# A change to a kernel

A Trainium2 kernel in raw Bass. Each change is traced through the code before it is run; then its result is given, and at the end why.

## The inputs

From the reference program:

~~~python
kernel_name = 'mk_decoder_preln_d1_seqx_r4_a886c4'
~~~

The reference program's inputs, by name, type and shape:

~~~text
x: float32 [4, 1024, 256]
ctx_1024: float32 [4, 77, 256]
L0_attn_WQ: float32 [256, 256]
L0_attn_WK: float32 [256, 256]
L0_attn_WO: float32 [256, 256]
L0_attn_Winv: float32 [256, 256]
L0_attn_U_b: float32 [256, 64]
L0_attn_V_b: float32 [256, 64]
L0_attn_W_b: float32 [256, 64]
L0_attn_bias_b: float32 [256]
L0_attn_U_t: float32 [256, 64]
L0_attn_V_t: float32 [256, 64]
L0_attn_W_t: float32 [256, 64]
L0_attn_X_t: float32 [256, 64]
L0_attn_bias_t: float32 [256]
L0_attn_alpha_bi: float32 []
L0_attn_alpha_tri: float32 []
L0_xattn_q_w: float32 [256, 256]
L0_xattn_k_w: float32 [256, 256]
L0_xattn_norm_w: float32 [256]
L0_xattn_gate_w: float32 [256, 256]
L0_xattn_gate_b: float32 [256]
L0_ffn_w_gate: float32 [704, 256]
L0_ffn_w_up: float32 [704, 256]
L0_ffn_w_down: float32 [256, 704]
~~~

## The kernel

This version passes the check below. Parts that the changes do not touch are left out, as marked.

~~~python
from contextlib import ExitStack
import concourse.bass as bass
from concourse import mybir
F32 = mybir.dt.float32
F32R = mybir.dt.float32r
BF16 = mybir.dt.bfloat16
I32 = mybir.dt.int32
ALU = mybir.AluOpType
ACT = mybir.ActivationFunctionType
AX = mybir.AxisListType
P = 128
LN_EPS = 1e-5
# ... lines 13 to 21 left out
def decoder_layer(nc, x, ctx_in, WQ, WK, WO, Winv, U_b, V_b, W_b, bias_b, U_t, V_t, W_t, X_t, bias_t,
                  alpha_bi, alpha_tri, q_w, k_w, norm_w, gate_w, gate_b, w_gate, w_up, w_down, out):
    B, S, D = x.shape
    C = ctx_in.shape[1]
    R = U_b.shape[1]
    I = w_gate.shape[0]
    KD = D // P
    TPB = S // P
    NT = B * TPB
    HALF = TPB // 2
    HTOK = HALF * P
    KI = -(-I // P)
    ILAST = I - (KI - 1) * P
# ... lines 35 to 37 left out
    CTX0 = P - C
    PAD = C % 2
    OWN = PAD + C
    SCALE = float(D) ** -0.5
    assert D == 2 * P and HTOK == 512 and R == 64 and CH <= 512 and C <= P and CH % QBLOCK == 0
# ... lines 43 to 48 left out
    with ExitStack() as ctx:
        def sb(name, shape, dt=F32):
            return ctx.enter_context(nc.sbuf_tensor(name, shape, dt))
        def sem(name):
            return ctx.enter_context(nc.semaphore(name))
        ident = sb("ident", [P, P])
# ... lines 55 to 70 left out
        ctx_rows = sb("ctx_rows", [C, B, D])
        out_w1 = sb("out_w1", [P, D])
        out_w2 = sb("out_w2", [R + 1, D])
        ctx_keys = sb("ctx_keys", [P, KD, B * C])
        X = sb("X", [P, NT, D])
# ... lines 76 to 111 left out
        RAW = 2 * KI * D + KD * I
        RPB = RAW // B
        RBLK = RPB // QBLOCK
        raw = early[:, :, :].rearrange("p a n -> p (a n)")
        wg_r = raw[:, 0:KI * D].rearrange("p (a n) -> p a n", a=KI)
        wu_r = raw[:, KI * D:2 * KI * D].rearrange("p (a n) -> p a n", a=KI)
        wd_r = raw[:, 2 * KI * D:RAW].rearrange("p (a n) -> p a n", a=KD)
        assert RAW <= 9 * KD * D and RPB % QBLOCK == 0 and RAW % B == 0
# ... lines 120 to 134 left out
        gwT_h, gwT_l = rooms(xq_parts, D, D)
        prob_flat = prob[:, :, :].rearrange("p a n -> p (a n)")
        vwb, ub2, inner, ut, vt, wt, xt, ut2, ctxT = rooms(prob_flat, 2 * R, 2 * R, 2 * R, R, R, R, R, R + 1, B * C)
        def over(t, *shape):
            size, f = 1, t
            for n_ in shape:
                size *= n_
            if len(t.shape) == 3:
                f = t[:, :, :].rearrange("p a n -> p (a n)")
            elif len(t.shape) == 4:
                f = t[:, :, :, :].rearrange("p a b n -> p (a b n)")
            f = f[:, 0:size]
            return f if len(shape) == 1 else f.rearrange("p (a n) -> p a n", a=shape[0])
        wdT = xn_sums[:, 0:KI * D].rearrange("p (a n) -> p a n", a=KI)
        sg, hh, hy = (over(prob, 3, I)[:, k, :] for k in range(3))
        hm, ht, hq = (over(probT, 3, I)[:, k, :] for k in range(3))
        xh0, xh1, xy, xm = (nrm[:, k, :] for k in range(4))
        xq = dmix_x[:, 2, :]
        xh = (xh0, xh1)
        hqT = over(th, KI, P)
        tri0 = xn_sums[0:R, 0:HTOK]
        pos = over(th, S).bitcast(I32)
        xs = sb("xs", [P, 4, XB])
        hs = sb("hs", [P, 5, HB])
# ... lines 159 to 165 stand in the diff
        prep_ev = sem("prep_ev")
        prep_v = sem("prep_v")
        s_st1, s_mv1, s_rs1, s_xn, s_t1, s_xnT = (sem(n) for n in ("st1", "mv1", "rs1", "xn_ready", "t1", "xnT_ready"))
        s_ve1 = sem("ve1")
        s_proj, s_used, s_z, s_tri0, s_tri = (sem(n) for n in ("proj", "proj_used", "zE_ready", "tri0_ready", "tri_ready"))
        s_y, s_x1, s_st2, s_mv2, s_fac, s_fc = (sem(n) for n in ("y_ready", "x1_ready", "st2_s", "mv2_s", "factors", "factor_steps"))
        s_n, s_hid, s_v, s_base, s_t2, s_nT, s_tt, s_tT = (sem(n) for n in ("n_ready", "hid_ready", "V_ready", "base_ready", "t2", "nT_ready", "tt", "tT_ready"))
        s_g, s_gz, s_th = (sem(n) for n in ("gate_ready", "gz_ready", "th_ready"))
        s_S, s_mx, s_nb, s_exp, s_pt, s_pT, s_pv = (sem(n) for n in ("logits", "max_s", "nbias_s", "exp_done", "pt", "pT_ready", "pv"))
        s_ri, s_d, s_e, s_x2, s_st3, s_mv3 = (sem(n) for n in ("ri", "dmix1", "dmix2", "x2_ready", "st3_s", "mv3_s"))
        s_r3 = sem("rstd3_ready")
        s_fillc, s_fillw, s_xr = sem("vector_consts"), sem("weight_steps"), sem("xr_ready")
        s_ag3 = sem("aggr3")
        s_pad, s_wsc, s_wy, s_wm, s_ws, s_wchain = (sem(n) for n in ("pad_cleared", "w_scales", "w_scaled", "w_rounder", "w_sum", "w_chain"))
        s_lo, s_neg, s_xy, s_hy = (sem(n) for n in ("xq_low_ready", "mean3_ready", "xy_ready", "hy_ready"))
        s_wlo = sem("w_low_ready")
        s_wq = sem("weights_quant")
        s_wt = sem("weights_turned")
        s_wT = sem("weights_ready")
        s_xh, s_xc, s_xq, s_t3, s_xqT = (sem(n) for n in ("xh_ready", "x_chain", "xq_ready", "t3", "xqT_ready"))
        s_gu, s_sg, s_h, s_hc, s_hm, s_ht, s_hr, s_hq = (sem(n) for n in ("gu", "silu", "h_ready", "h_chain", "hm_ready", "ht_ready", "hr_ready", "hq_ready"))
        s_xm, s_xa = sem("xm_ready"), sem("x_added")
        s_xnTl, s_nTl, s_tTl, s_ck, s_ckl = (sem(n) for n in ("xnT_low", "nT_low", "keys_low", "ctx_keys_high", "ctx_keys_low"))
        s_sh = sem("shift1_steps")
        s_th2, s_hqT, s_dn, s_y3, s_out = (sem(n) for n in ("hq_turned", "hqT_ready", "down", "y3_ready", "stored"))
        x_v = x.rearrange("b (t p) d -> b p t d", p=P)
        out_v = out.rearrange("b (t p) d -> (b t) p d", p=P)
        def rows(w):
            return w.rearrange("(j p) n -> p j n", p=P)
        block = ctx.enter_context(nc.Block())
        @block.sync
        def _(sp):
# ... lines 198 to 204 stand in the diff
                 (bb[:], bias_b.rearrange("(j p) -> p j", p=P)), (bt[:], bias_t.rearrange("(j p) -> p j", p=P)),
                 (alphas[:, 0:1], alpha_bi.broadcast_to([P, 1])), (alphas[:, 1:2], alpha_tri.broadcast_to([P, 1])))
            load(3, (qw, rows(q_w)), (kw, rows(k_w)), (gw, rows(gate_w)),
                 (norm_col[:], norm_w.rearrange("(j p) -> p j", p=P)),
                 (norm_row[:], norm_w.rearrange("(a n) -> a n", a=1).broadcast_to([P, D])),
# ... lines 210 to 217 stand in the diff
                     (dst[0:ILAST, KI - 1, :], src[(KI - 1) * P:I, :]))
            load(5, (wd_r, rows(w_down)))
            with sp.Fori(0, NT) as n:
                sp.wait_ge(s_y3, START + n + 1)
                sp.dma_start(out_v[n], X[:, n, :]).then_inc(s_out, 16)
            sp.wait_ge(s_out, 16 * NT)
        @block.gpsimd
        def _(pool):
            g = nc.gpsimd
            steps = [0]
            g.sem_inc(s_v, START)
            def after(ins):
                ins.then_inc(s_pc, 1)
                steps[0] += 1
                pool.wait_ge(s_pc, steps[0])
            after(g.memset(ident[:], 0.0))
            after(g.affine_select(out=ident[:], in_=ident[:], compare_op=ALU.not_equal, fill=1.0, base=0,
                                  pattern=[[-1, P]], channel_multiplier=1))
            after(g.tensor_copy(ident16[:], ident[:]))
            after(g.memset(causal[:], 0.0))
            after(g.affine_select(out=causal[:], in_=causal[:], compare_op=ALU.is_ge, fill=MASKED, base=0,
# ... lines 239 to 246 left out
            def rstd_half(q, h):
                c = slice(h * HALF, (h + 1) * HALF)
# ... lines 249 to 255 left out
            def factors_half(b, h):
                q = b * 2 + h
                c = slice(h * HALF, (h + 1) * HALF)
# ... lines 259 to 283 left out
            def base_half(b, h):
                q = b * 2 + h
                pool.wait_ge(s_hid, q + 1)
                for i in range(h * HALF, (h + 1) * HALF):
                    last = g.tensor_tensor(X[:, b * TPB + i, :], X[:, b * TPB + i, :], hid[:, i, :], ALU.add)
                last.then_inc(s_base, 1)
            def wait_apart(col, sem_, value):
                pool.wait_ge(sem_, value)
                g.tensor_tensor(pool_carrier[:, col:col + 1], powers[:, 0, 0:1], powers[:, 1, 0:1], ALU.add)
# ... lines 293 to 309 left out
            def rstd3_part(part):
                c = slice(0, NT - TPB) if part == 0 else slice(NT - TPB, NT)
# ... lines 312 to 315 left out
            def batch(b, more):
                if more:
                    rstd_half(b * 2 + 2, 0)
                base_half(b, 0)
                if more:
# ... lines 321 to 323 left out
                if not more:
                    rstd3_part(0)
                raw_scaled(b)
                if more:
                    factors_half(b + 1, 0)
                raw_rounded(b)
                if more:
# ... lines 331 to 338 left out
            with pool.Fori(0, B - 1) as b:
                batch(b, True)
            batch(B - 1, False)
# ... lines 342 to 369 left out
        def _(act):
# ... lines 371 to 373 left out
            def xnT_half(q, h):
                for j in range(2):
                    act.wait_ge(s_t1, q * 2 + (j + 1))
                    act.wait_ge(s_proj, q * 4)
                    a.activation(xnT_h[:, :, j * 2 * P:(j + 1) * 2 * P],
                                 ps[:, 6 + j, :].rearrange("p (k n) -> p k n", k=KD), ACT.Copy).then_inc(s_xnT, 1)
            def nT_pair(b, j):
                act.wait_ge(s_t2, START + b * 4 + (j + 1))
                a.activation(nT_h[:, :, j * 2 * P:(j + 1) * 2 * P],
                             ps[:, T2_BANK[j], :].rearrange("p (k n) -> p k n", k=KD), ACT.Copy).then_inc(s_nT, 1)
            def keys_half(b, h):
                for m in range(KD):
                    act.wait_ge(s_tt, b * 4 + (h * 2 + m + 1))
                    a.activation(keys_h[:, m, OWN + h * HTOK:OWN + (h + 1) * HTOK], ps[:, TT_BANK[h] + m, :],
                                 ACT.Copy).then_inc(s_tT, 1)
            def ctx_keys_batch(b):
                act.wait_ge(s_t2, START + b * 4 + 1)
                carry()
                a.activation(keys_h[:, :, PAD:OWN], ctx_keys[:, :, bass.ds(b * C, C)], ACT.Copy).then_inc(s_ck, 1)
            carried = [0]
            def carry():
                k = carried[0]
                a.activation(act_carrier[:, k:k + 1], powers[:, 0, 0:1], ACT.Copy)
                carried[0] += 1
            def xn_half(b, q, h):
                act.wait_ge(s_rs1, q + 1)
                act.wait_ge(s_t1, q * 2)
                act.wait_ge(s_tri, q)
                carry()
                for i in range(h * HALF, (h + 1) * HALF):
                    last = a.activation(xn[:, i % HALF, :], X[:, b * TPB + i, :], ACT.Identity,
                                        bias=shift1[:, i:i + 1], scale=rstd1[:, i:i + 1])
                last.then_inc(s_xn, 1)
            def hid_half(b, h):
# ... lines 408 to 412 left out
                for i in range(h * HALF, (h + 1) * HALF):
                    last = a.activation(hid[:, i, :], X[:, b * TPB + i, :], ACT.Identity, bias=sm[:, 9, i:i + 1],
# ... lines 415 to 427 left out
            def turn_tile(b, i):
                if i >= 2:
                    act.wait_ge(s_pv, START + b * TPB + (i - 1))
                for c, blocks in enumerate(chunks[i]):
# ... lines 432 to 434 left out
                    if m0 == 0:
                        a.activation(probT[0:C, i % 2, 0, :], ps[0:C, bank, 0:P], ACT.Copy)
                        last = a.activation(probT[:, i % 2, 1:m, :], ps[:, bank, P:m * P], ACT.Copy)
                    else:
                        last = a.activation(probT[:, i % 2, m0:m0 + m, :], ps[:, bank, 0:m * P], ACT.Copy)
                    last.then_inc(s_pT, 1)
            def w_high(t):
                act.wait_ge(s_wt, t + 1)
                a.activation((wg_h, wu_h)[t // KD][:, t % KD, :].rearrange("p (c n) -> p c n", c=2),
                             ps[:, 6:8, 0:CH], ACT.Copy).then_inc(s_wT, 1)
            def wd_copy(t):
                act.wait_ge(s_wt, 2 * KD + (t + 1))
                bank = 6 + t % 2
                if 2 * t + 2 < KI:
                    last = a.activation(wdT[:, 2 * t:2 * t + 2, :], ps[:, bank, :], ACT.Copy)
                else:
                    a.activation(wdT[:, KI - 2, :], ps[:, bank, 0:D], ACT.Copy)
                    last = a.activation(wdT[0:ILAST, KI - 1, :], ps[0:ILAST, bank, D:2 * D], ACT.Copy)
                last.then_inc(s_wT, 1)
            def norm3(m, u):
                fixed = isinstance(m, int)
                act.wait_ge(s_neg, 1 if fixed and m < NT - TPB else 2)
                if not (fixed and m < 2):
                    act.wait_ge(s_xy, m - 1)
                at = (lambda k: rstd3[:, k, m:m + 1]) if fixed else (lambda k: rstd3[:, k, bass.ds(m, 1)])
                a.activation(xh[u], X[:, m, :], ACT.Identity, bias=at(1), scale=at(0)).then_inc(s_xh, 1)
            def batch(b, more):
# ... lines 462 to 469 stand in the diff
                        xnT_half(b * 2 + (2 + i // 5), i // 5)
                    for t in GATES[i]:
# ... lines 472 to 479 stand in the diff
                            nT_pair(b + 1, 0)
                            nT_pair(b + 1, 1)
                            ctx_keys_batch(b + 1)
                            keys_half(b + 1, 0)
                        if i == TPB + 1:
                            nT_pair(b + 1, 2)
                            nT_pair(b + 1, 3)
                    else:
                        if 3 <= i < 3 + 2 * KD:
                            w_high(i - 3)
                        if i == 7:
                            wd_copy(0)
                            wd_copy(1)
                        if i == 8:
                            wd_copy(2)
                            norm3(0, 0)
                            norm3(1, 1)
            xn_half(0, 0, 0)
            xnT_half(0, 0)
            act.wait_ge(w_in[1], 16 * 5)
            a.activation(proj_h[:, :, 5 * R:6 * R], xt[:], ACT.Copy)
            act.wait_ge(prep_mm, 2)
            for m in range(KD):
                a.activation(proj_h[:, m, 0:5 * R], ps[:, m, 0:5 * R], ACT.Copy)
                last = a.activation(proj_h[:, m, 6 * R:7 * R], ps[:, m, 5 * R:6 * R], ACT.Copy)
            last.then_inc(prep_ev, 1)
            act.wait_ge(prep_mm, 3)
            a.activation(woT, ps[:, 2, :].rearrange("p (j n) -> p j n", j=KD), ACT.Copy).then_inc(prep_ev, 1)
            act.wait_ge(prep_mm, 4)
            a.activation(out_w1[:], ps[:, 2, 0:D], ACT.Copy)
            a.activation(out_w2[:], ps[0:R + 1, 2, D:2 * D], ACT.Copy).then_inc(prep_ev, 1)
# ... lines 511 to 521 stand in the diff
            last.then_inc(prep_ev, 1)
            act.wait_ge(prep_ev, 6)
            if PAD:
# ... lines 525 to 532 stand in the diff
            with act.Fori(0, B - 1) as b:
                batch(b, True)
            batch(B - 1, False)
            def x_high(m, u):
                act.wait_ge(s_t3, m + 1)
                a.activation(xq_h[:, u, :, :], ps[:, 4, 0:KD * P].rearrange("p (k n) -> p k n", k=KD),
                             ACT.Copy).then_inc(s_xqT, 1)
            def down_turn(n):
                act.wait_ge(s_th2, n + 1)
                act.wait_ge(s_dn, START + n)
                a.activation(hqT[:, 0:4, :], ps[:, 5, :].rearrange("p (k n) -> p k n", n=P), ACT.Copy)
                a.activation(hqT[:, 4, :], ps[:, 6, 0:P], ACT.Copy)
                a.activation(hqT[0:ILAST, 5, :], ps[0:ILAST, 6, P:2 * P], ACT.Copy).then_inc(s_hqT, 1)
            def silu(n, c, first=False):
                act.wait_ge(s_gu, n * 2 + (c + 1))
                if not first:
                    act.wait_ge(s_h, n * 2 - (1 - c))
                a.activation(sg[:, c * CH:(c + 1) * CH], ps[:, c, 0:CH], ACT.Silu).then_inc(s_sg, 1)
            def step(n, u, done=2, left=3):
                if left >= 1:
                    x_high(n + 1, 1 - u)
# ... lines 554 to 573 left out
        def _(pe):
            mm = nc.tensor.matmul
            turn = nc.tensor.transpose
# ... lines 577 to 583 left out
            def make_inner():
# ... lines 585 to 589 left out
                last.then_inc(prep_mm, 1)
            def make_proj_w():
                pe.wait_ge(w_in[1], 16 * 5)
                pe.wait_ge(prep_v, 1)
                for m in range(KD):
                    c = slice(m * P, (m + 1) * P)
# ... lines 596 to 598 left out
                        for k in range(KD):
                            last = mm(ps[:, m, dst:dst + R], w_[:, k, c], r_[:, k, :], start=(k == 0), stop=(k == KD - 1))
                last.then_inc(prep_mm, 1)
            def turn_weight(bank, w_):
                for j in range(KD):
                    for i in range(KD):
                        last = turn(ps[:, bank, j * D + i * P:j * D + (i + 1) * P], w_[:, i, j * P:(j + 1) * P], ident[:])
                last.then_inc(prep_mm, 1)
            def make_out_w():
                pe.wait_ge(prep_v, 3)
                pe.wait_ge(prep_ev, 2)
                for k in range(KD):
                    mm(ps[:, 2, 0:D], ub2[:, k, :], woT[:, k, :], start=(k == 0), stop=(k == KD - 1))
                for k in range(KD):
                    last = mm(ps[0:R + 1, 2, D:2 * D], ut2[:, k, :], woT[:, k, :], start=(k == 0), stop=(k == KD - 1))
                last.then_inc(prep_mm, 1)
            def make_att_w():
                for m in range(KD):
                    for k in range(KD):
                        last = mm(ps[:, 5, m * D:(m + 1) * D], kw[:, k, m * P:(m + 1) * P], qw[:, k, :],
                                  start=(k == 0), stop=(k == KD - 1))
# ... lines 620 to 633 stand in the diff
                        last = mm(ps[:, 4 + m, 0:B * C], att_wT[:, k, m * P:(m + 1) * P], ctxT[:, k, :],
                                  start=(k == 0), stop=(k == KD - 1))
                last.then_inc(prep_mm, 1)
            def t1_half(b, q, h):
                pe.wait_ge(s_xn, q + 1)
                if h:
                    pe.wait_ge(s_x1, b * TPB + HALF)
                elif not isinstance(q, int):
                    pe.wait_ge(s_tTl, q * 2)
                for j in range(2):
                    for k in range(KD):
                        for t in range(2):
                            last = turn(ps[:, 6 + j, (k * 2 + t) * P:(k * 2 + t + 1) * P],
                                        xn[:, j * 2 + t, k * P:(k + 1) * P], ident[:])
                    last.then_inc(s_t1, 1)
            def proj_tiles(q, ts):
                for t in ts:
                    if t == 0:
                        pe.wait_ge(s_xnTl, q * 2 + 2)
                    if t >= 2:
                        pe.wait_ge(s_used, q * 4 + (t - 1))
                    m = R if t == 3 else P
                    for k in range(KD):
                        c = slice(t * P, t * P + m)
                        last = mm_parts(ps[0:m, 6 + t % 2, :], (proj_h[:, k, c], proj_l[:, k, c]),
                                        (xnT_h[:, k, :], xnT_l[:, k, :]), start=(k == 0), stop=(k == KD - 1))
                    last.then_inc(s_proj, 1)
            def y_half(b, h):
# ... lines 662 to 666 left out
                for i in range(h * HALF, (h + 1) * HALF):
                    c = slice(i * P, (i + 1) * P)
# ... lines 669 to 671 left out
            def t2_pair(b, j):
# ... lines 673 to 675 left out
                for k in range(KD):
                    for t in range(2):
                        last = turn(ps[:, T2_BANK[j], (k * 2 + t) * P:(k * 2 + t + 1) * P],
                                    nrm[:, j * 2 + t, k * P:(k + 1) * P], ident[:])
                last.then_inc(s_t2, 1)
            def tt_half(b, h):
                pe.wait_ge(s_nTl, b * 4 + (h * 2 + 2))
                t = slice(h * HTOK, (h + 1) * HTOK)
                for m in range(KD):
                    c = slice(m * P, (m + 1) * P)
# ... lines 686 to 689 left out
            def gate_tile(b, i):
                if i >= 2 and i % 2 == 0:
                    pe.wait_ge(s_gz, b * TPB + i)
                c = slice(i * P, (i + 1) * P)
                for k in range(KD):
                    last = mm_parts(ps[:, 2, (i % 2) * D:(i % 2 + 1) * D], (nT_h[:, k, c], nT_l[:, k, c]),
                                    (gwT_h[:, k, :], gwT_l[:, k, :]), start=(k == 0), stop=(k == KD - 1))
                last.then_inc(s_g, 1)
            def logits_tile(b, i):
# ... lines 699 to 707 left out
                q = slice(i * P, (i + 1) * P)
                L = (i + 2) * P
                for lo in [v for v in (CTX0 - PAD, 512, 1024) if v < L]:
                    hi = min(L, (lo // 512 + 1) * 512)
                    diag = hi == L
                    t = slice(lo - CTX0 + PAD, hi - CTX0 + PAD)
# ... lines 714 to 720 left out
            def turn_tile(b, i):
                pe.wait_ge(s_exp, START + b * TPB + (i + 1))
                for c, blocks in enumerate(chunks[i]):
# ... lines 724 to 726 left out
                    for s_, m in enumerate(blocks):
                        if m == 0:
                            last = turn(ps[0:C, 3 + k % 2, 0:P], prob[:, i % 2, CTX0:P], ident[:])
                        else:
                            last = turn(ps[:, 3 + k % 2, s_ * P:(s_ + 1) * P], prob[:, i % 2, m * P:(m + 1) * P], ident[:])
                    last.then_inc(s_pt, 1)
            def pv_tile(b, i):
# ... lines 734 to 738 left out
                crow = ctx_rows[:, b, :]
                mm(ps[:, 5, 0:D], probT[0:C, i % 2, 0, :], crow, start=True, stop=False)
# ... lines 741 to 743 left out
            def turn_w(t):
                src, k = (wg_r, wu_r)[t // KD], t % KD
                pe.wait_ge(s_wq, 2 if t < KD else 3)
                if t == 0:
                    pe.wait_ge(s_tTl, B * 4)
                else:
                    pe.wait_ge(s_wlo, t)
                for r in range(KI):
                    rows_ = P if r < KI - 1 else ILAST
                    lo, hi = r * P, r * P + rows_
                    if lo < CH < hi:
                        turn(ps[:, 6, lo:CH], src[0:CH - lo, r, k * P:(k + 1) * P], ident[0:CH - lo, 0:CH - lo])
                        last = turn(ps[:, 7, 0:hi - CH], src[CH - lo:rows_, r, k * P:(k + 1) * P],
                                    ident[CH - lo:rows_, CH - lo:rows_])
                    else:
                        bank, off = (6, lo) if hi <= CH else (7, lo - CH)
                        last = turn(ps[:, bank, off:off + rows_], src[0:rows_, r, k * P:(k + 1) * P],
                                    ident[0:rows_, 0:rows_])
                last.then_inc(s_wt, 1)
            def turn_wd(t):
                pe.wait_ge(s_wq, B)
# ... lines 765 to 767 left out
                for v in range(2):
                    kt = 2 * t + v
                    cols = P if kt < KI - 1 else ILAST
                    for r in range(KD):
                        last = turn(ps[0:cols, 6 + t % 2, v * D + r * P:v * D + (r + 1) * P],
                                    wd_r[:, r, kt * P:kt * P + cols], ident[:])
                last.then_inc(s_wt, 1)
            def batch(b, more):
                for i in range(TPB + 2):
                    if i < TPB:
                        logits_tile(b, i)
                    if more and i == 5:
# ... lines 780 to 782 left out
                    if more:
                        if i == 4:
                            proj_tiles(b * 2 + 2, (2, 3))
                        if i == 7:
                            proj_tiles(b * 2 + 3, (2, 3))
# ... lines 788 to 795 left out
                    if more and i == 6:
                        proj_tiles(b * 2 + 3, (0, 1))
                    if i >= 2:
                        pv_tile(b, i - 2)
                    if more:
                        if i == 2:
                            t1_half(b + 1, b * 2 + 2, 0)
                        if i == 3:
                            proj_tiles(b * 2 + 2, (0, 1))
# ... lines 805 to 813 left out
                            turn_w(i - 3)
                        if i == 7:
                            turn_wd(0)
                            turn_wd(1)
                        if i == 8:
                            turn_wd(2)
            make_inner()
            pe.wait_ge(s_const, 1)
            t1_half(0, 0, 0)
            make_proj_w()
            pe.wait_ge(w_in[2], 16 * 7)
            turn_weight(2, wo)
            pe.wait_ge(prep_v, 2)
            proj_tiles(0, (0, 1))
            make_out_w()
            proj_tiles(0, (2,))
            pe.wait_ge(w_in[3], 16 * 6)
            make_att_w()
            proj_tiles(0, (3,))
            turn_weight(3, gw)
            pe.wait_ge(prep_ev, 3)
# ... lines 835 to 844 stand in the diff
            t2_pair(0, 2)
            t2_pair(0, 3)
            pe.wait_ge(prep_v, 8)
            pe.wait_ge(prep_ev, 6)
            with pe.Fori(0, B - 1) as b:
                batch(b, True)
            batch(B - 1, False)
            def x_turn(m, first=False):
                pe.wait_ge(s_xq, m + 1)
                if not first:
                    pe.wait_ge(s_lo, m)
                for k in range(KD):
                    last = turn(ps[:, 4, k * P:(k + 1) * P], xq[:, k * P:(k + 1) * P], ident[:])
                last.then_inc(s_t3, 1)
            def gate_up(n, u, c, first=False):
                pe.wait_ge(s_lo, n + 1)
                if not first:
                    pe.wait_ge(s_h, n * 2 - (1 - c))
                cols = slice(c * CH, (c + 1) * CH)
                for bank, wh, wl in ((c, wg_h, wg_l), (2 + c, wu_h, wu_l)):
# ... lines 865 to 870 left out
            def h_turn(n, first=False):
# ... lines 872 to 874 left out
                for k in range(KI):
                    cols = P if k < KI - 1 else ILAST
                    last = turn(ps[0:cols, 5 + k // 4, (k % 4) * P:(k % 4 + 1) * P], hq[:, k * P:k * P + cols], ident[:])
                last.then_inc(s_th2, 1)
            def down(n):
                pe.wait_ge(s_hqT, START + n + 1)
                pe.wait_ge(s_y3, START + n)
                for k in range(KI):
                    rows_ = P if k < KI - 1 else ILAST
                    last = mm(ps[:, 7, 0:D], hqT[0:rows_, k, :], wdT[0:rows_, k, :], start=(k == 0), stop=(k == KI - 1))
# ... lines 885 to 896 left out
            pe.wait_ge(s_wT, 2 * KD + 3)
            gate_up(0, 0, 0, first=True)
            for n in range(4):
                step(n, n % 2, done=n)
            with pe.Fori(0, NT // 2 - 4) as pr:
                step(pr * 2 + 4, 0)
                step(pr * 2 + 5, 1)
            for n in range(NT - 4, NT):
                step(n, n % 2, last=(n == NT - 1))
            for n in range(NT - 2, NT):
                h_turn(n)
                down(n)
        @block.vector
        def _(ve):
            v = nc.vector
            for s_ in (s_d, s_y3):
                v.sem_inc(s_, START)
            carried = [0]
            def wait_apart(sem_, value):
                ve.wait_ge(sem_, value)
# ... lines 917 to 923 stand in the diff
                last.then_inc(s_st1, 1)
                wait_apart(s_st1, q + 1)
                for i in range(c0, c0 + HALF):
                    last = v.bn_aggr(mv[:, i, :], st[:, i, :])
                last.then_inc(s_mv1, 1)
            def low(o, whole, high):
                return v.tensor_tensor(o, whole, high.bitcast(F32), ALU.subtract)
            def xnT_low(q):
                for j in range(2):
                    c = slice(j * 2 * P, (j + 1) * 2 * P)
                    ve.wait_ge(s_xnT, q * 2 + (j + 1))
                    low(xnT_l[:, :, c], ps[:, 6 + j, :].rearrange("p (k n) -> p k n", k=KD),
                        xnT_h[:, :, c]).then_inc(s_xnTl, 1)
            def nT_low(b, pairs):
                for j in pairs:
                    c = slice(j * 2 * P, (j + 1) * 2 * P)
                    ve.wait_ge(s_nT, b * 4 + (j + 1))
                    low(nT_l[:, :, c], ps[:, T2_BANK[j], :].rearrange("p (k n) -> p k n", k=KD),
                        nT_h[:, :, c]).then_inc(s_nTl, 1)
            def keys_low(b, h):
                c = slice(OWN + h * HTOK, OWN + (h + 1) * HTOK)
                for m in range(KD):
                    ve.wait_ge(s_tT, b * 4 + (h * 2 + m + 1))
                    low(keys_l[:, m, c], ps[:, TT_BANK[h] + m, :], keys_h[:, m, c]).then_inc(s_tTl, 1)
            def ctx_keys_low(b):
                ve.wait_ge(s_ck, b + 1)
                part = ctx_keys[:, :, 0:C] if isinstance(b, int) else ctx_keys[:, :, bass.ds(b * C, C)]
                low(keys_l[:, :, PAD:OWN], part, keys_h[:, :, PAD:OWN]).then_inc(s_ckl, 1)
# ... lines 952 to 962 left out
            def tri_half(q, h):
                c = slice(h * HTOK, (h + 1) * HTOK)
# ... lines 965 to 972 left out
            def x1_half(b, h):
                q = b * 2 + h
                for i in range(h * HALF, (h + 1) * HALF):
                    n = b * TPB + i
                    ve.wait_ge(s_y, b * TPB + (i // 2 * 2 + 2))
                    v.scalar_tensor_tensor(X[:, n, :], ps[:, 6 + i % HALF // 2, (i % 2) * D:(i % 2 + 1) * D], inv_count[:, i:i + 1], X[:, n, :],
                                           ALU.mult, ALU.add).then_inc(s_x1, 1)
                    if i > h * HALF:
                        wait_apart(s_x1, n)
                        v.bn_stats(st2[:, i % HALF - 1, :], X[:, n - 1, :])
                wait_apart(s_x1, b * TPB + (h + 1) * HALF)
                v.bn_stats(st2[:, HALF - 1, :], X[:, b * TPB + ((h + 1) * HALF - 1), :]).then_inc(s_st2, 1)
# ... lines 985 to 988 left out
            def norm2_half(b, h):
                q = b * 2 + h
                ve.wait_ge(s_fac, q + 1)
                if not (isinstance(b, int) and b == 0):
                    ve.wait_ge(s_t2, START + q * 2 - 2)
                    ve.wait_ge(s_v, START + q - 1)
                for i in range(h * HALF, (h + 1) * HALF):
                    last = v.tensor_scalar(nrm[:, i, :], X[:, b * TPB + i, :], mv2[:, i, 0:1], sm[:, 7, i:i + 1],
                                           ALU.subtract, ALU.mult)
                last.then_inc(s_n, 1)
# ... lines 999 to 1004 left out
            def max_tile(b, i):
                n = b * TPB + i
                ve.wait_ge(s_S, n + 1)
                v.tensor_reduce(mx[:, i:i + 1], flat[:, CTX0:(i + 2) * P], AX.X, ALU.max).then_inc(s_mx, 1)
                ve.wait_ge(s_mx, n + 1)
                v.tensor_scalar(nbias[:, i:i + 1], mx[:, i:i + 1], -SCALE, None, ALU.mult).then_inc(s_nb, 1)
            def mix_tile(b, i):
# ... lines 1012 to 1024 left out
                v.scalar_tensor_tensor(X[:, n, :], dmix[:, 1, :], 0.5, X[:, n, :], ALU.mult, ALU.add).then_inc(s_x2, 1)
                wait_apart(s_x2, n + 1)
                v.bn_stats(st3[:], X[:, n, :]).then_inc(s_st3, 1)
# ... lines 1028 to 1031 left out
            def raw_scales(b):
                part = raw[:, bass.ds(b * RPB, RPB)] if not isinstance(b, int) else raw[:, b * RPB:(b + 1) * RPB]
                ve.wait_ge(w_in[5], 16 * 5)
                v.tensor_reduce(wsc[:, 0, :], part.rearrange("p (b k) -> p b k", k=QBLOCK), AX.X, ALU.max,
# ... lines 1036 to 1054 left out
            def shift3(part):
                c = slice(0, NT - TPB) if part == 0 else slice(NT - TPB, NT)
# ... lines 1057 to 1062 left out
            def x_max(m, u):
                ve.wait_ge(s_xh, m + 1)
                v.tensor_reduce(xs[:, 0, :], blk(xh[u]), AX.X, ALU.max, apply_absolute_value=True).then_inc(s_xc, 1)
# ... lines 1066 to 1077 left out
            def x_exponent(m):
                ve.wait_ge(s_xy, m + 1)
                v.tensor_scalar(xm.bitcast(I32), xy.bitcast(I32), EXPONENT_BITS, None, ALU.bitwise_and).then_inc(s_xc, 1)
            def x_rounder(m):
                ve.wait_ge(s_xc, m * XSTEPS + 4)
                v.tensor_scalar(xm, xm, 1.0, ROUNDER, ALU.max, ALU.mult).then_inc(s_xm, 1)
            def x_low(m, u):
                ve.wait_ge(s_xqT, m + 1)
                v.tensor_tensor(xq_l[:, u, :, :], ps[:, 4, 0:KD * P].rearrange("p (k n) -> p k n", k=KD),
                                xq_h[:, u, :, :].bitcast(F32), ALU.subtract).then_inc(s_lo, 1)
            def x_chain(m):
                x_max(m, m)
                x_scales(m)
                x_inverse(m)
                x_scaled(m, m)
                x_exponent(m)
                x_rounder(m)
            def batch(b, more):
                for i in range(TPB + 2):
                    if more and i == 0:
                        norm1_half(b + 1, b * 2 + 2, 0)
# ... lines 1099 to 1106 stand in the diff
                            x1_half(b + 1, 0)
                        if i == 7:
                            tri_half(b * 2 + 3, 1)
                        if i == TPB:
                            x1_half(b + 1, 1)
                            nT_low(b + 1, (0, 1))
# ... lines 1113 to 1121 stand in the diff
                            norm1_half(b + 1, b * 2 + 3, 1)
                        if i == 6:
                            bi_half(b + 1, b * 2 + 3, 1)
                    if i == 4:
                        raw_scales(b)
                    if i >= 2:
                        mix_tile(b, i - 2)
# ... lines 1129 to 1134 stand in the diff
                            xnT_low(b * 2 + 3)
                        if i == 6:
# ... lines 1137 to 1144 stand in the diff
                        if i == 6:
                            shift3(0)
                        if i == 8:
                            x_chain(0)
            norm1_half(0, 0, 0)
            ve.wait_ge(prep_mm, 1)
            v.tensor_copy(inner[:], ps[:, 0, 0:2 * P].rearrange("p (j n) -> p j n", j=KD)).then_inc(prep_v, 1)
            norm1_half(0, 1, 1)
            ve.wait_ge(s_const, 1)
            v.reciprocal(inv_count[:], tok[:])
            xnT_low(0)
            ve.wait_ge(prep_ev, 1)
            for m in range(KD):
                low(proj_l[:, m, 0:5 * R], ps[:, m, 0:5 * R], proj_h[:, m, 0:5 * R])
                low(proj_l[:, m, 6 * R:7 * R], ps[:, m, 5 * R:6 * R], proj_h[:, m, 6 * R:7 * R])
            low(proj_l[:, :, 5 * R:6 * R], xt[:], proj_h[:, :, 5 * R:6 * R]).then_inc(prep_v, 1)
            ve.wait_ge(w_in[2], 16 * 7)
            v.tensor_scalar(ub2[:, :, R:2 * R], ub2[:, :, 0:R], alphas[:, 0:1], None, ALU.mult)
            v.tensor_scalar(ut2[:, :, 0:R], ut[:], alphas[:, 1:2], None, ALU.mult)
            v.scalar_tensor_tensor(bb[:], bb[:], alphas[:, 0:1], bb[:], ALU.mult, ALU.add).then_inc(s_fillc, 1)
            ve.wait_ge(s_fillc, 1)
            v.scalar_tensor_tensor(ut2[:, :, R], bt[:], alphas[:, 1:2], bb[:], ALU.mult, ALU.add).then_inc(prep_v, 1)
            v.reciprocal(inv_row[R:2 * R, 0:HTOK], pos[R:2 * R, 0:HTOK])
            v.tensor_copy(tri[R:R + 1, :], pos[R:R + 1, :]).then_inc(prep_v, 1)
            ve.wait_ge(prep_v, 4)
            bi_half(0, 0, 0)
            tri_half(0, 0)
            ve.wait_ge(prep_mm, 5)
            ve.wait_ge(w_in[3], 16 * 6)
            for m in range(KD):
                last = v.tensor_tensor(att_wT[:, m, :], ps[:, 5, m * D:(m + 1) * D], norm_row[:], ALU.mult)
            last.then_inc(prep_v, 1)
            ve.wait_ge(prep_v, 5)
            for m in range(KD):
                last = v.tensor_scalar(att_w[:, m, :], att_wT[:, m, :], norm_col[:, m:m + 1], None, ALU.mult)
            last.then_inc(s_fillc, 1)
            ve.wait_ge(s_fillc, 2)
            v.tensor_copy(att_h, att_w).then_inc(s_fillc, 1)
            ve.wait_ge(s_fillc, 3)
            low(att_l, att_w, att_h).then_inc(prep_v, 1)
# ... lines 1185 to 1207 stand in the diff
            def h_chunk(n, c):
                ve.wait_ge(s_sg, n * 2 + (c + 1))
                v.tensor_tensor(hh[:, c * CH:(c + 1) * CH], sg[:, c * CH:(c + 1) * CH], ps[:, 2 + c, 0:CH],
                                ALU.mult).then_inc(s_h, 1)
            def h_max(n):
                ve.wait_ge(s_h, n * 2 + 2)
                v.tensor_reduce(hs[:, 0, :], blk(hh), AX.X, ALU.max, apply_absolute_value=True).then_inc(s_hc, 1)
            def h_scales(n, row):
                ve.wait_ge(s_hc, n * HSTEPS + 1)
                v.tensor_scalar(hs[:, row, :], hs[:, 0, :], 1.0 / FP4_TOP, SCALE_FLOOR, ALU.mult, ALU.max)
                v.tensor_scalar(hs[:, 2, :], hs[:, 0, :], TIE_DOWN / FP4_TOP, SCALE_FLOOR, ALU.mult, ALU.max).then_inc(s_hc, 1)
            def h_inverse(n):
                ve.wait_ge(s_hc, n * HSTEPS + 2)
                v.reciprocal(hs[:, 3, :], hs[:, 2, :]).then_inc(s_hc, 1)
            def h_scaled(n, first):
                ve.wait_ge(s_hc, n * HSTEPS + 3)
                if not first:
                    ve.wait_ge(s_ht, n)
                v.tensor_tensor(blk(hy), blk(hh), wide(hs[:, 3, :], HB), ALU.mult).then_inc(s_hy, 1)
            def h_exponent(n, first):
                ve.wait_ge(s_hy, n + 1)
# ... lines 1229 to 1239 left out
            def last_sum(n):
                ve.wait_ge(s_dn, START + n + 1)
                v.tensor_tensor(X[:, n, :], ps[:, 7, 0:D], X[:, n, :], ALU.add).then_inc(s_y3, 1)
# ... lines 1243 to 1305 left out
~~~

## The check

Each version is built for the chip and then run in the instruction-level simulator with its race detector on. The run must end, and the outputs must be finite and agree with the reference within bounds. A version can fail by a data race, a semaphore race, a deadlock, NaN or inf, wrong values, a read of memory that it has not written, or a refusal by the build. The simulator fills memory that was never written with NaN and refuses most reads of bytes that still belong to an earlier tile. The race detector takes semaphore waits and drains, with what follows from them, as order. Queue order serves between TensorE's matmuls and transposes, except in the row-tile case below; on another engine it does not order a compute instruction's write after an earlier compute instruction's read, whatever the distance. It also counts as data races, when nothing orders them, two engines on one PSUM bank and 32-partition quadrant, reads included; two matmuls from different row tiles of one tiling mode into one bank and quadrant; and two Pool instructions in which different Q7 cores both read or both write the same 16 partitions, the cores being counted from each operand's start partition. A wait on an engine's compute instruction covers its earlier compute instructions. Most reads of SBUF or PSUM bytes last written under another tensor's name are refused, padding included.

## Change 1, to the kernel above

~~~diff
--- before.py
+++ after.py
@@ -159,7 +159,7 @@
         ps = ctx.enter_context(nc.psum_tensor("ps", [P, 8, 512], F32))
         flat = ps[:, :, :].rearrange("p b n -> p (b n)")
         w_in = [sem(f"w_in{k}") for k in range(6)]
-        x_in = sem("x_in")
+        x_in = [sem(f"x_in{h}") for h in range(2)]
         s_const = sem("s_const")
         s_pc = sem("s_pc")
         prep_mm = sem("prep_mm")
@@ -198,7 +198,11 @@
             def load(k, *pairs):
                 for dst, src in pairs:
                     sp.dma_start(dst, src, allow_slow_non_contiguous=len(src.shape) == 2 and src.shape[1] <= KD).then_inc(w_in[k], 16)
-            sp.dma_start(X[:, 0:TPB, :], x_v[0]).then_inc(x_in, 16)
+            def load_x(b):
+                for h in range(2):
+                    t = slice(h * HALF, (h + 1) * HALF)
+                    sp.dma_start(X[:, b * TPB + t.start:b * TPB + t.stop, :], x_v[b][:, t, :]).then_inc(x_in[h], 16)
+            load_x(0)
             load(0, (winv, rows(Winv)), (vwb[:, :, 0:R], rows(V_b)), (vwb[:, :, R:2 * R], rows(W_b)))
             load(1, (wq, rows(WQ)), (wk, rows(WK)), (vt[:], rows(V_t)), (wt[:], rows(W_t)), (xt[:], rows(X_t)))
             load(2, (wo, rows(WO)), (ub2[:, :, 0:R], rows(U_b)), (ut[:], rows(U_t)),
@@ -210,8 +214,8 @@
                  (gate_row[:], gate_b.rearrange("(a n) -> a n", a=1).broadcast_to([P, D])))
             load(4, (ctx_rows[:], ctx_in.rearrange("b c d -> c b d")))
             for b in range(1, B):
-                sp.wait_ge(x_in, 16 * b)
-                sp.dma_start(X[:, b * TPB:(b + 1) * TPB, :], x_v[b]).then_inc(x_in, 16)
+                sp.wait_ge(x_in[1], 16 * b)
+                load_x(b)
             sp.wait_ge(s_pad, 1)
             for dst, src in ((wg_r, w_gate), (wu_r, w_up)):
                 load(5, (dst[:, 0:KI - 1, :], rows(src[0:(KI - 1) * P, :])),
@@ -462,8 +466,6 @@
                 for i in range(TPB + 2):
                     if i < TPB:
                         exp_tile(b, i)
-                    if more and i in (2, 5):
-                        xn_half(b + 1, b * 2 + (2 + i // 5), i // 5)
                     if 1 <= i <= TPB:
                         turn_tile(b, i - 1)
                     if more and i in (2, 5):
@@ -472,8 +474,11 @@
                         gate_tile(b, t)
                     if i == 0:
                         keys_half(b, 1)
+                    if i == 3:
                         hid_half(b, 1)
                     if more:
+                        if i in (1, 4):
+                            xn_half(b + 1, b * 2 + (2 + i // 4), i // 4)
                         if i == 6:
                             hid_half(b + 1, 0)
                         if i == TPB:
@@ -511,11 +516,13 @@
             xn_half(0, 1, 1)
             act.wait_ge(prep_mm, 6)
             a.activation(gwT_h, ps[:, 3, :].rearrange("p (j n) -> p j n", j=KD), ACT.Copy).then_inc(prep_ev, 1)
-            xnT_half(1, 1)
             act.wait_ge(prep_mm, 7)
             for k in range(KD):
-                last = a.activation(ctxT[:, k, :], ps[:, k, 0:B * C], ACT.Copy)
+                last = a.activation(ctxT[:, k, :], ps[:, 4 + k, 0:B * C], ACT.Copy)
             last.then_inc(prep_ev, 1)
+            xnT_half(1, 1)
+            nT_pair(0, 0)
+            nT_pair(0, 1)
             act.wait_ge(prep_mm, 8)
             for m in range(KD):
                 last = a.activation(ctx_keys[:, m, :], ps[:, 4 + m, 0:B * C], ACT.Copy)
@@ -525,8 +532,6 @@
                 a.activation(keys_h[:, :, 0:PAD], ctx_keys[:, :, 0:PAD], ACT.Copy)
             a.activation(keys_h[:, :, PAD:OWN], ctx_keys[:, :, 0:C], ACT.Copy).then_inc(s_ck, 1)
             hid_half(0, 0)
-            nT_pair(0, 0)
-            nT_pair(0, 1)
             keys_half(0, 0)
             nT_pair(0, 2)
             nT_pair(0, 3)
@@ -620,14 +625,12 @@
                 last.then_inc(prep_mm, 1)
             def turn_ctx():
                 pe.wait_ge(w_in[4], 16)
-                pe.wait_ge(prep_ev, 1)
-                pe.wait_ge(prep_v, 2)
+                pe.wait_ge(prep_v, 5)
                 for k in range(KD):
                     for b in range(B):
-                        last = turn(ps[:, k, b * C:(b + 1) * C], ctx_rows[:, b, k * P:(k + 1) * P], ident[0:C, 0:C])
+                        last = turn(ps[:, 4 + k, b * C:(b + 1) * C], ctx_rows[:, b, k * P:(k + 1) * P], ident[0:C, 0:C])
                 last.then_inc(prep_mm, 1)
             def make_ctx_keys():
-                pe.wait_ge(prep_v, 5)
                 pe.wait_ge(prep_ev, 5)
                 for m in range(KD):
                     for k in range(KD):
@@ -835,10 +838,11 @@
             y_half(0, 0)
             turn_ctx()
             t1_half(0, 1, 1)
-            make_ctx_keys()
-            proj_tiles(1, range(4))
+            proj_tiles(1, (0, 1))
             t2_pair(0, 0)
             t2_pair(0, 1)
+            proj_tiles(1, (2, 3))
+            make_ctx_keys()
             y_half(0, 1)
             pe.wait_ge(prep_v, 6)
             tt_half(0, 0)
@@ -917,7 +921,7 @@
                 v.memset(carrier[:, carried[0]:carried[0] + 1], 0.0)
                 carried[0] += 1
             def norm1_half(b, q, h):
-                wait_apart(x_in, b * 16 + 16)
+                wait_apart(x_in[h], b * 16 + 16)
                 c0 = h * HALF
                 for i in range(c0, c0 + HALF):
                     last = v.bn_stats(st[:, i, :], X[:, b * TPB + i, :])
@@ -1099,8 +1103,6 @@
                     if i < TPB:
                         max_tile(b, i)
                     if more:
-                        if i == 3:
-                            xnT_low(b * 2 + 2)
                         if i == 4:
                             tri_half(b * 2 + 2, 0)
                         if i == 5:
@@ -1113,9 +1115,10 @@
                             ctx_keys_low(b + 1)
                         if i == TPB + 1:
                             norm2_half(b + 1, 1)
+                            nT_low(b + 1, (2, 3))
                     for t in GATES[i]:
                         gate_tile(b, t)
-                    if i == 0:
+                    if i == 1:
                         keys_low(b, 1)
                     if more:
                         if i == 1:
@@ -1129,6 +1132,8 @@
                     if i == 5:
                         raw_rounder(b)
                     if more:
+                        if i == 2:
+                            xnT_low(b * 2 + 2)
                         if i == 3:
                             bi_half(b + 1, b * 2 + 2, 0)
                         if i == 5:
@@ -1137,8 +1142,6 @@
                             norm2_half(b + 1, 0)
                         if i == TPB:
                             keys_low(b + 1, 0)
-                        if i == TPB + 1:
-                            nT_low(b + 1, (2, 3))
                     else:
                         if 3 <= i < 3 + 2 * KD:
                             w_low(i - 3)
@@ -1185,23 +1188,23 @@
             x1_half(0, 0)
             v.reciprocal(inv_row[R:2 * R, HTOK:S], pos[R:2 * R, HTOK:S]).then_inc(prep_v, 1)
             xnT_low(1)
-            ve.wait_ge(prep_ev, 4)
-            low(gwT_l, ps[:, 3, :].rearrange("p (j n) -> p j n", j=KD), gwT_h).then_inc(prep_v, 1)
+            norm2_half(0, 0)
             ve.wait_ge(prep_v, 7)
             bi_half(0, 1, 1)
             tri_half(1, 1)
-            norm2_half(0, 0)
+            nT_low(0, (0, 1))
             x1_half(0, 1)
-            nT_low(0, (0, 1))
-            norm2_half(0, 1)
-            ve.wait_ge(prep_mm, 8)
-            v.memset(wg_r[:, KI - 1, :], 0.0)
-            v.memset(wu_r[:, KI - 1, :], 0.0).then_inc(s_pad, 1)
+            ve.wait_ge(prep_ev, 4)
+            low(gwT_l, ps[:, 3, :].rearrange("p (j n) -> p j n", j=KD), gwT_h).then_inc(prep_v, 1)
             ctx_keys_low(0)
             if PAD:
                 low(keys_l[:, :, 0:PAD], ctx_keys[:, :, 0:PAD], keys_h[:, :, 0:PAD])
             keys_low(0, 0)
+            norm2_half(0, 1)
             nT_low(0, (2, 3))
+            ve.wait_ge(prep_mm, 8)
+            v.memset(wg_r[:, KI - 1, :], 0.0)
+            v.memset(wu_r[:, KI - 1, :], 0.0).then_inc(s_pad, 1)
             with ve.Fori(0, B - 1) as b:
                 batch(b, True)
             batch(B - 1, False)
~~~

### Trace

1. Hunks in order.
 - `x_in` becomes two semaphores, one per half of a batch.
 - SP: `load_x(b)` issues two DMAs, half 0 to `x_in[0]` and half 1 to `x_in[1]`. Later batches wait on `x_in[1]` only.
 - ACT `batch`: `xn_half` moves from i = 2, 5 to i = 1, 4, and `hid_half(b, 1)` from i = 0 to i = 3.
 - ACT prologue: ctxT is read from banks 4 and 5. `xnT_half(1, 1)` and `nT_pair(0, 0/1)` are reordered around it.
 - PE prologue: `turn_ctx` writes banks 4 and 5 after `prep_v` 5. `make_ctx_keys` moves behind t2 pairs 0, 1 and projection tiles 2, 3.
 - DVE: `norm1_half` waits on `x_in[h]`. In `batch`, `xnT_low`, `nT_low(2,3)` and `keys_low(b,1)` move, and the prologue is reordered.

2. X slices. The shapes follow from `HTOK == 512` and P = 128: HALF = 4 and TPB = 8. `X[:, b*8+0 : b*8+4, :]` takes `x_v[b][:, 0:4, :]` and the second DMA takes 4:8. Source and destination are [128, 4, 256]. `norm1_half(b, q, h)` reads tiles b*8 + h*4 onward, the same half. Bytes and bounds agree. Readers later in the chain (`xn_half`, `x1_half`) follow from the st1/rstd1 steps of their half.

3. Semaphore values in SP. Batch 0 issues A0 (`x_in[0]` += 16) and A1 (`x_in[1]` += 16). Before batch 1 stands `sp.wait_ge(x_in[1], 16 * b)`, so 16, which A1 meets. Then B0 (`x_in[0]` += 16) and B1 are issued. Question: is A0's increment known to be complete when B0 starts? Nothing on SP waits for `x_in[0]`. DVE does wait for it in `norm1_half(0, 0, 0)`, but SP takes no signal from DVE before the loop over b: `sp.wait_ge(s_pad, 1)` comes after that loop.

4. Does A1's completion stand for A0's? The Trainium skill's DMA page says that completion is not FIFO per issuing engine, and that two DMAs in flight sharing one semaphore can satisfy a wait before the earlier has fully landed. The same page says the increment is a strongly ordered write on each SDMA engine. Both transfers span 128 partitions, so with sixteen engines each the silicon might in practice deliver A0 first. That argument needs the engine assignment and is not a semaphore wait. The check takes waits, drains and what follows from them as order, and no wait links A0 to B0.

5. Consequence on the first trip. DVE executes `wait_apart(x_in[0], 16)` for batch 0. A0's 16 and B0's 16 can both be outstanding, so the 16 can be met by a mixture of A0 and B0 increments. Before the change one semaphore carried one DMA at a time, since `sp.wait_ge(x_in, 16 * b)` preceded each next DMA. For `x_in[1]` that discipline remains; for `x_in[0]` it is gone. The middle trip b repeats the pattern: batch b's half 0 and batch b+1's half 0 are separated only by `x_in[1]`. Other multi-DMA semaphores differ: `w_in[1]` is waited for at 16*5, which is its total, and `s_out` is waited for only at 16*NT.

6. `turn_ctx` in banks 4, 5. Bank 5 held the `make_att_w` result, read by DVE before `prep_v` 5, and PE now waits for 5. ACT reads ctxT, then gives `prep_ev` 5, and `make_ctx_keys` waits for 5 before rewriting banks 4, 5. The rows 0:C identity slice is unchanged. `att_wT` is ready because `turn_ctx`'s `prep_v` 5 wait is earlier on PE. Closed.

7. Prologue deadlock question. PE: `turn_ctx`, t1(1), projection 0, 1, t2 0, 1, projection 2, 3, `make_ctx_keys`, y(1), tt(0).
 - `xnT_low(1)` releases projection tile 0.
 - `norm2_half(0, 0)` stands before `bi_half(0, 1, 1)` and releases t2; the bi half then releases tile 2 through `s_used`.
 - ACT's `ctxT` needs `prep_mm` 7, which PE gives before t1(1), and the nT pairs follow.
 - DVE's `nT_low(0, (0, 1))` comes after tri and before `x1_half(0, 1)`. y(1) on PE needs no DVE step behind it on the printed lines.
 - `norm2_half(0, 1)` after `keys_low(0, 0)` releases t2 2, 3, which PE issues after tt(0).
 No cycle shows.

8. Bank 3. `gwT_l` now reads it after nT and x1. The same omission covers `TT_BANK[0]` against ACT's ctx_keys read of banks 4 and 5, now later than `nT_pair`.

9. Loop, first trip. `xn_half(b+1, 2b+2, 0)` at i = 1 waits for `s_tri` 2b+2 and `s_t1` 4b+4, both from the batch before. At i = 4 it waits for `s_t1` 4b+6, given by `t1_half` at PE i = 2, and for `s_tri` 2b+3, from DVE i = 4 after PE's projection tiles 2, 3 at i = 4. PE needs nothing later from ACT for them. `hid_half(b, 1)` at i = 3 precedes that.

10. `keys_low(b, 1)` at i = 1: `t1_half` at i = 2 waits for `s_tTl` q*2 = 4b+4, so that write to banks 6, 7 stays behind it. Whether `logits_tile(b, 1)` waits for this half is in left-out lines. `xnT_low(2b+2)` at DVE i = 2 follows ACT's i = 2 copies and releases PE's i = 3 projection through `s_xnTl`. `nT_low(2,3)` at i = 9 follows `norm2_half` and ACT's pairs.

11. Weighing. The loop and prologue moves close where printed. The `x_in[0]` reuse is in printed lines and is met at the start: batch 1's half-0 increment has no wait ordering it after batch 0's, nor after DVE's wait for 16. The expected first failure is a semaphore race on `x_in[0]`; a hidden bank conflict ranks second. The main doubt is whether the detector orders DMAs of one queue.

Verdict before the run: it fails with a semaphore race (chance of passing: 30 in 100).

### Result

The version passed the check.

## Why change 1 passed

A near version failed with a semaphore race:

~~~text
SemaphoreRace: DVE (I-2889) waits for semaphore $106 x_in >= 16, which can be met by SP (I-52) (incremented it to 16) and also by SP (I-53) (incremented it to 32): on hardware the wait may pass after either.
~~~

From that version to this one:

~~~diff
--- before.py
+++ after.py
@@ -160,5 +160,5 @@
         flat = ps[:, :, :].rearrange("p b n -> p (b n)")
         w_in = [sem(f"w_in{k}") for k in range(6)]
-        x_in = sem("x_in")
+        x_in = [sem(f"x_in{h}") for h in range(2)]
         s_const = sem("s_const")
         s_pc = sem("s_pc")
@@ -202,5 +202,5 @@
                 for h in range(2):
                     t = slice(h * HALF, (h + 1) * HALF)
-                    sp.dma_start(X[:, b * TPB + t.start:b * TPB + t.stop, :], x_v[b][:, t, :]).then_inc(x_in, 16)
+                    sp.dma_start(X[:, b * TPB + t.start:b * TPB + t.stop, :], x_v[b][:, t, :]).then_inc(x_in[h], 16)
             load_x(0)
             load(0, (winv, rows(Winv)), (vwb[:, :, 0:R], rows(V_b)), (vwb[:, :, R:2 * R], rows(W_b)))
@@ -215,5 +215,5 @@
             load(4, (ctx_rows[:], ctx_in.rearrange("b c d -> c b d")))
             for b in range(1, B):
-                sp.wait_ge(x_in, 32 * b)
+                sp.wait_ge(x_in[1], 16 * b)
                 load_x(b)
             sp.wait_ge(s_pad, 1)
@@ -922,5 +922,5 @@
                 carried[0] += 1
             def norm1_half(b, q, h):
-                wait_apart(x_in, b * 32 + (h + 1) * 16)
+                wait_apart(x_in[h], b * 16 + 16)
                 c0 = h * HALF
                 for i in range(c0, c0 + HALF):
~~~

The riskiest change is the reuse of `x_in[0]`. SP never waits on it, yet batch 1's half 0 increments it again, and DVE waits with `wait_apart(x_in[h], b * 16 + 16)`.

The near version put both halves on one `x_in`. Its message names the pair: SP I-52 raises the semaphore to 16 and I-53 to 32, and DVE's wait for 16 "may pass after either". With two semaphores, the halves in flight together no longer share a count.

What separates batches is `sp.wait_ge(x_in[1], 16 * b)` before `load_x(b)`. Half 1 is issued after half 0 on SP, on the same queue, and each half uses all 16 SDMA engines. So 16 on `x_in[1]` likely also orders half 0's increment before the next batch's; the pass agrees, though no message spells it out.

The DMA skill page supports this on the chip for these shapes. Both sides have 128 partitions as the slowest dimension, so each half uses all 16 SDMA engines. Each engine's increment is a strongly ordered write, landing after that engine's earlier writes. All sixteen increments of half 1 therefore imply all sixteen of half 0. A chip was not run.

The trace in hindsight. Step 4 went wrong. It said the engine argument "is not a semaphore wait" and that "no wait links A0 to B0". `sp.wait_ge(x_in[1], 16 * b)` is that wait, because A0 is issued just before A1 on the same queue, both use all 16 SDMA engines, and each engine's increment lands after that engine's earlier writes.

Step 4 also left "the engine assignment" open. It can be counted: [128, 4, 256] on both sides gives k = 16 for each half. The page's warning against FIFO completion concerns a k = 1 DMA after a k = 16 one, and its shared-semaphore warning concerns one semaphore for two DMAs in flight.

Step 5 then falls: "for `x_in[0]` it is gone" is false, since A0 and B0 are never both outstanding. Step 11 rested on it. The counts in steps 3, 9 and 10 hold. Step 8's bank question stayed undecided; the run reported no conflict.

To carry over. When one load is split over two semaphores and the issuer waits only on the later half, check whether that wait covers the earlier half: same issuing queue, and shapes that give both DMAs all 16 engines.
